# A change to a kernel

A Trainium2 kernel in Tile. Each change is traced through the code before it is run; then its result is given, and at the end why.

## The inputs

From the reference program:

~~~python
kernel_name = 'mk_adj_preln_d1_adj_768_0c56ca'
def setup_inputs(seed: int = 0):
    np.random.seed(seed)
    _w = jnp.asarray
    def _rec_inputs():
        import jax
        import jax.numpy as jnp
        _gk = jax.random.key(seed)
        x = -0.0001538 + 1 * jax.random.normal(jax.random.fold_in(_gk, 1), (128, 128, 768), jnp.float32)
        _a = jax.random.bernoulli(jax.random.fold_in(_gk, 2), 0.125, (128, 128, 128))
        _af = _a.astype(jnp.float32)
        _af = _af * jax.random.uniform(jax.random.fold_in(_gk, 3), (128, 128, 128), jnp.float32, 0.05, 0.999992)
        adj = _af
        return x, adj
    x, adj = _rec_inputs()
    def _L0_gnn_setup():
        import jax, jax.numpy as jnp
        import numpy as np
        B, N, D, H = (8, 1024, 768, 12)
        HD = D // H
        def _split_heads(x):
            b, n, _ = x.shape
            return x.reshape(b, n, H, HD).transpose(0, 2, 1, 3)
        key = jax.random.key(seed)
        ks = jax.random.split(key, 10)
        input_graph = jax.random.normal(ks[0], (B, N, D), dtype=jnp.float32)
        u = jax.random.uniform(ks[1], (B, N, N), dtype=jnp.float32)
        keep = jax.random.uniform(ks[2], (B, N, N)) < 0.15
        adj = jnp.where(keep, u, 0.0)
        s = 1.0 / np.sqrt(D)
        Wq = jax.random.normal(ks[3], (D, D), dtype=jnp.float32) * s
        bq = jnp.zeros((D,), dtype=jnp.float32)
        Wk = jax.random.normal(ks[4], (D, D), dtype=jnp.float32) * s
        bk = jnp.zeros((D,), dtype=jnp.float32)
        Wv = jax.random.normal(ks[5], (D, D), dtype=jnp.float32) * s
        bv = jnp.zeros((D,), dtype=jnp.float32)
        beta = jnp.asarray(0.1, dtype=jnp.float32)
        return {'input_graph': input_graph, 'adj': adj, 'Wq': Wq, 'bq': bq, 'Wk': Wk, 'bk': bk, 'Wv': Wv, 'bv': bv, 'beta': beta}
    _L0_gnn_all = _L0_gnn_setup()
    _L0_gnn_in = {k: v for k, v in _L0_gnn_all.items() if k in ('Wq', 'bq', 'Wk', 'bk', 'Wv', 'bv', 'beta', )}
    del _L0_gnn_all
    return {
        "x": x,
        "adj": adj,
        "L0_gnn_Wq": _L0_gnn_in["Wq"],
        "L0_gnn_bq": _L0_gnn_in["bq"],
        "L0_gnn_Wk": _L0_gnn_in["Wk"],
        "L0_gnn_bk": _L0_gnn_in["bk"],
        "L0_gnn_Wv": _L0_gnn_in["Wv"],
        "L0_gnn_bv": _L0_gnn_in["bv"],
        "L0_gnn_beta": _L0_gnn_in["beta"],
    }
~~~

## The kernel

This version passes the check below. Parts that the changes do not touch are left out, as marked.

~~~python
import math
from collections import deque
from contextlib import ExitStack
import concourse.bass as bass
import concourse.tile as tile
from concourse import mybir
from concourse.masks import make_identity
from concourse._compat import with_exitstack
F32 = mybir.dt.float32
I32 = mybir.dt.int32
U8 = mybir.dt.uint8
AF = mybir.ActivationFunctionType
ALU = mybir.AluOpType
AX = mybir.AxisListType
P = 128
HEADS = 12
GRP = 4
EPS = 1e-5
MASKED = -9000000000000000.0
SCORE_CAP = 60.0
BIAS_CAP = 20.0
SUM_CAP = 1e15
# ... lines 23 to 46 left out
PRODUCTS = (
# ... lines 48 to 57 left out
    ("S0", "T0", "a", (((0, 2), 1),)),
    ("A01", "T13", "b", (((0, 1), 1),)),
    ("A02", "T1", "c", (((0, 0), 1),)),
    ("S5", "B22", "a", (((1, 2), 1),)),
    ("S11", "T11", "b", (((1, 1), 1),)),
)
SUMS_A = (
    ("S9", "A01", "A10", 1), ("S10", "A11", "A12", 1), ("S2", "A10", "A00", -1), ("S8", "A10", "A11", 1),
    ("S6", "S2", "A02", 1), ("S3", "A00", "A01", 1), ("S7", "A01", "S10", -1), ("S14", "S7", "A02", 1),
    ("S0", "A00", "A02", -1), ("S5", "A12", "S6", -1), ("S11", "A11", "A01", -1),
)
SUMS_B = (
    ("T9", "-B01", "B12", -1), ("T2", "B01", "B02", 1), ("T2", "T2", "B22", 1), ("T10", "B10", "B12", 1),
    ("T0", "B00", "B02", 1), ("T12", "-B00", "B12", -1), ("T6", "T0", "B22", 1), ("T7", "T10", "B21", -1),
    ("T1", "T6", "B20", 1), ("T1", "T1", "B21", -1), ("T4", "T10", "B20", -1), ("T11", "B11", "B12", 1),
# ... lines 73 to 86 stand in the diff
    nc = tc.nc
    B, N, D = x.shape
    HD = D // HEADS
    NC = D // P
    NG = B // GRP
    W = GRP * N
    H2 = W // 2
    VH = D // 2
    VE = HD + 1
    ISCALE = math.sqrt(HD)
    SQ = 32
    NB = P // SQ
    QD = D // NB
    assert N == P and 2 * HD == P and B % GRP == 0 and W == 512 and NC == 6 and GRP == 4
    const = ctx.enter_context(tc.tile_pool(name="const", bufs=1))
    work = ctx.enter_context(tc.tile_pool(name="work", bufs=4))
    stat = ctx.enter_context(tc.tile_pool(name="stat", bufs=4))
    dram = ctx.enter_context(tc.tile_pool(name="dram", bufs=1, space=bass.MemoryType.DRAM))
    psum = ctx.enter_context(tc.tile_pool(name="psum", bufs=1, space=bass.MemoryType.PSUM))
    pairs = deque(psum.tile([P, 2, W], F32, name=f"pair{i}") for i in range(4))
    take, give = pairs.popleft, pairs.append
    xg, xp, A, full, biasT, vt, qk = {}, {}, {}, {}, {}, {}, {}
# ... lines 109 to 113 left out
        if (G, r) in ((0, 0), (1, 1)):
# ... lines 115 to 121 left out
    def load_x(G, r):
        home_x(G, r)
        src = x[G * GRP + 2 * r:G * GRP + 2 * r + 2].rearrange("g (b i) (a f) -> a i (g b) f", i=SQ, a=NB)
        for a in range(NB):
            nc.sync.dma_start(xp[G, r][a * SQ:(a + 1) * SQ], src[a])
    home_x(0, 0)
    for g in range(2):
        t = xg[0, g]
        for h, engine in enumerate((nc.sync, nc.scalar)):
            rows = slice(h * HD, (h + 1) * HD)
            engine.dma_start(t[rows].rearrange("p b f -> p (b f)"), x[g, rows])
    spot = 2 * RAW + 2 * D
    ident = flat(spot, spot + P)
    make_identity(nc, ident)
    mean8 = flat(spot + P, spot + 2 * P).rearrange("p (a i) -> p a i", i=SQ)
    nhalf = const.tile([P, 1], F32, name="nhalf")
# ... lines 138 to 143 stand in the diff
    nc.gpsimd.memset(seen, 0.0)
    vring = [const.tile([P, 2 * GRP, VE], F32, name=f"v{i}") for i in range(6)]
    nv = [0]
    wt = {}
    rows_of = {}
    for name, w in (("q", wq), ("k", wk), ("v", wv)):
        rows_of[name] = w.rearrange("(a c j) n -> a j c n", a=NB, j=SQ)
    def load_cols(engine, t, name, at, chunks=slice(0, NC)):
        for a in range(NB):
            engine.dma_start(t[a * SQ:(a + 1) * SQ], rows_of[name][a][:, chunks, at:at + t.shape[-1]])
    def raw_qk(u, t, parts, engines=(nc.sync, nc.sync)):
        v = t.rearrange("p (c i j n) -> p c i j n", c=NC, i=2, j=3)
        for lo, hi in parts:
            for i, name in enumerate(("q", "k")):
# ... lines 158 to 175 left out
    sequence = [(sl, n) for sl in ("qk0", "v", "qk1") for n in ORDER[sl]]
    resident = {key: const.tile([P, 7, P], F32, name=f"res_{key[0]}_{key[1]}") for key in (sequence[at] for at in RESIDENT)}
# ... lines 178 to 180 left out
    def prepare(sl):
        def home(name):
# ... lines 183 to 185 left out
            return work.tile([P, 7, P], F32, tag="T", name=f"prep_{sl}_{n}", bufs=RING)
# ... lines 187 to 195 left out
        def sums(name):
            for out, a, b, sign in SUMS_B:
                if out == name:
                    if out not in made:
                        made[out] = home(out)
                    at = [quarters(made[q]) if q in made else wt[sl, q] for q in (a.strip("-"), b)]
                    sum_to(nc.vector, quarters(made[out]), at[0], a[0] == "-", at[1], sign)
        def finish(name):
            n = [i for i, p in enumerate(PRODUCTS) if p[1] == name][0]
# ... lines 205 to 207 left out
            else:
                t, b = home(name), wt[sl, name]
                for z, c, i in ((0, 0, 0), (3, 1, 0), (4, 1, 1)):
                    nc.scalar.copy(t[:, z], b[:, c, i])
                rest(n, t, b[:, 0, 0], b[:, 0, 1], b[:, 1, 1])
        steps = []
        for group in (("T9",), ("T12",), ("T2",), ("T11",), ("B01",), ("B12",), ("B21",), ("B22",), ("T0", "T6", "T1"),
                      ("T10", "T7", "T4", "T13")):
            for name in group:
                if name[0] == "T":
                    steps.append(lambda name=name: sums(name))
# ... lines 219 to 225 stand in the diff
            G, sl, n = ring[nt[0]]
            nt[0] += 1
            t = tz[G, sl, n] = work.tile([P, 7, P], F32, tag="T", name=f"T_{G}_{sl}_{n}", bufs=RING)
            nc.sync.dma_start(t, kept[sl, n])
    raw_qk(0, flat(0, RAW), ((0, 1),), (nc.sync, nc.scalar))
    raw_qk(0, flat(0, RAW), ((1, 2),))
    load_x(0, 1)
    raw_qk(0, flat(0, RAW), ((2, 3),))
    tables = const.tile([P, 1], F32, name="tables")
    loaded = nc.scalar.activation(tables, nhalf, AF.Relu)
# ... lines 236 to 249 stand in the diff
        return st[G].rearrange("p b (h m) -> p b h m", h=2)[:, lo:hi, :, n]
    def moments_1(G, lo, hi):
        n = hi - lo
        bank = pm[G, lo, "bank"] = take()
        pm[G, lo] = bank[:, 0, 0:4 * n].rearrange("p (s b h) -> p s b h", s=2, h=2)
# ... lines 255 to 257 left out
        mean = stat.tile([P, n], F32, tag="mean", name=f"mean_{G}_{lo}", bufs=1)
        nc.vector.tensor_reduce(mean, pm[G, lo][:, 0], AX.X, ALU.add)
        d = stat.tile([P, n, 2], F32, tag="dev", name=f"dev_{G}_{lo}", bufs=1)
        nc.vector.tensor_tensor(d, halves(G, lo, hi, 1), mean[:, :, None].to_broadcast([P, n, 2]), ALU.add)
        nc.vector.tensor_tensor(d, d, d, ALU.mult)
        nc.vector.scalar_tensor_tensor(d, halves(G, lo, hi, 2), 2.0 / QD, d, op0=ALU.mult, op1=ALU.add)
        return mean, d
    def moments_2(G, lo, hi, mean, d):
# ... lines 266 to 269 left out
        ve = stat.tile([P, n], F32, tag="ve", name=f"ve_{G}_{lo}", bufs=1)
        nc.vector.tensor_reduce(ve, pm[G, lo][:, 1], AX.X, ALU.add)
        give(pm[G, lo, "bank"])
        nc.vector.tensor_scalar(ve, ve, -1.0, EPS, op0=ALU.mult, op1=ALU.add)
        r = stat.tile([P, n], F32, tag="rstd", name=f"rstd_{G}_{lo}", bufs=1)
        nc.gpsimd.tensor_tensor(r, ve, nhalf.to_broadcast([P, n]), ALU.pow)
        t = stat.tile([P, n], F32, tag="shift", name=f"shift_{G}_{lo}", bufs=1)
        shifted = nc.gpsimd.tensor_tensor(t, mean, r, ALU.mult)
        for b in range(lo, hi):
# ... lines 279 to 295 stand in the diff
        nc.vector.tensor_scalar(ve, mv[:, :, 1], EPS, None, op0=ALU.add)
        mean = stat.tile([P, GRP], F32, tag="meanrow", name=f"meanrow_{G}", bufs=1)
        nc.vector.tensor_scalar(mean, mv[:, :, 0], -1.0, None, op0=ALU.mult)
        t = stat.tile([P, 2, GRP], F32, tag="row2", name=f"row2_{G}", bufs=1)
        nc.gpsimd.tensor_tensor(t[:, 0], ve, nhalf.to_broadcast([P, GRP]), ALU.pow)
        nc.gpsimd.tensor_tensor(t[:, 1], mean, t[:, 0], ALU.mult)
        to = stat.tile([P, NB, 2, GRP], F32, tag="block2", name=f"block2_{G}", bufs=1)
        turned = dram.tile([SQ, NB, 2 * GRP], F32, name=f"turned_{G}")
        later(lambda: nc.sync.dma_start(turned.rearrange("i b s -> b i s"), t.rearrange("p s g -> p (s g)")), 5)
        later(lambda: nc.sync.dma_start(to.rearrange("p b s g -> p (b s g)"),
                                        turned.rearrange("i b s -> i (b s)")[None].to_broadcast([NB, SQ, NB * 2 * GRP])), 8)
        for g in range(GRP):
            for b in range(NB):
                rstd[G, g * NB + b], shift[G, g * NB + b] = to[:, b, 0, g:g + 1], to[:, b, 1, g:g + 1]
    def norm(G, g, lo=0, hi=NB):
# ... lines 311 to 319 left out
    def to_hT(G, r, k):
# ... lines 321 to 323 left out
    def sum_acts(G, name):
        _, a, b, sign = [row for row in SUMS_A if row[0] == name][0]
        t = full[G, name] = sbig[:, SPOT.index(name)]
        nc.vector.tensor_tensor(t, full[G, a], full[G, b], ALU.add if sign > 0 else ALU.subtract)
    def inner(G, name):
        t = full[G, name]
        e = nc.gpsimd
        e.tensor_tensor(t[:, 4:6], t[:, 1:2].to_broadcast([P, 2, P]), t[:, 0:4:3], ALU.subtract)
        e.tensor_tensor(t[:, 6], t[:, 0], t[:, 5], ALU.subtract)
        e.tensor_tensor(t[:, 7], t[:, 2], t[:, 6], ALU.subtract)
    def load_adj(G):
        t = work.tile([P, GRP, NB, SQ], F32, tag="adj", name=f"adj_{G}", bufs=1)
        src = adj[G * GRP:(G + 1) * GRP].rearrange("g (b i) (a j) -> a i (g b) j", i=SQ, a=NB)
        for a in range(NB):
            nc.sync.dma_start(t[a * SQ:(a + 1) * SQ].rearrange("p g b j -> p (g b) j"), src[a])
# ... lines 339 to 357 stand in the diff
        while len(deferred) < slots:
            deferred.append([])
        deferred[slots - 1].append(f)
    def overdue():
        if deferred:
            for f in deferred.popleft():
                f()
# ... lines 365 to 373 stand in the diff
            return t[:, i, g * N:(g + 1) * N]
        return t[:, 3 + 2 * g + i, :]
# ... lines 376 to 382 stand in the diff
        p = banks[chain].rearrange("p i (z w) -> p (i z) w", w=P)
        a = full[G, an]
        streamed = (sl, n) not in resident
        b = tz.pop((G, sl, n)) if streamed else resident[sl, n]
        acts = [a[:, z] for z in (0, 6, 4, 2, 7, 3, 5)]
        for z in range(7):
            lhs, rhs = (acts[z], b[:, z]) if sl == "v" else (b[:, z], acts[z])
            for q in range(0, P, HD):
                nc.tensor.matmul(p[q:q + HD, z, :], lhs[:, q:q + HD], rhs, start=(first and z % 4 == 0),
                                 stop=True, skip_group_check=True)
            turn()
        if streamed:
            load_T()
        yield
        for (r, j), sign in uses:
            key = (G, sl, r, j)
            op = ALU.add if sign > 0 else ALU.subtract
            if key not in qk:
                left[key] = sum(k == (r, j) for q in PRODUCTS for k, _ in q[3])
                t = qk[key] = home_qk(*key, zones=True)
                if sl == "v":
                    bias = bv_b[:, j * 2 * P:(j + 1) * 2 * P].rearrange("p (i n) -> p i n", i=2)
                    added[G] = nc.vector.tensor_tensor(t[:, 0:7:6], bias, p[:, 0:7:6], op)
                    nc.scalar.activation(t[:, 1:6], p[:, 1:6], AF.Copy, scale=float(sign))
                else:
                    oc = j + 3 * int(sl[2])
                    nc.scalar.activation(t[:, 0], p[:, 0], AF.Identity, bias=bqk[:, 0, oc:oc + 1], scale=float(sign))
                    nc.scalar.activation(t[:, 1:6], p[:, 1:6], AF.Copy, scale=float(sign))
                    opened[0] = nc.scalar.activation(t[:, 6], p[:, 6], AF.Identity, bias=bqk[:, 2, oc:oc + 1],
                                                     scale=float(sign))
            else:
                t = qk[key]
                added[G] = nc.vector.tensor_tensor(t, t, p[:, 0:7], op)
            left[key] -= 1
            if not left[key]:
                later(lambda r=r, j=j: decode(G, sl, r, j))
        if n == mine[-1]:
            give(banks.pop(chain))
        yield
    def decode(G, sl, r, j, e=nc.gpsimd):
        t = qk[G, sl, r, j]
        def twice(z):
            return t[:, z:z + 1].to_broadcast([P, 2, P])
        if sl != "v":
            e.tensor_tensor(t[:, 1:4:2], t[:, 1:4:2], twice(0), ALU.add)
            e.tensor_tensor(t[:, 2:5:2], t[:, 2:5:2], twice(1), ALU.add)
            e.tensor_tensor(t[:, 4], t[:, 4], t[:, 6], ALU.add)
            e.tensor_tensor(t[:, 5:7], t[:, 5:7], twice(2), ALU.add)
# ... lines 431 to 434 left out
            return t[:, z].rearrange("p (h d) -> p h d", d=HD)
        e.tensor_tensor(v[:, 0:2, 0:HD], heads(0), heads(3), ALU.add)
        e.tensor_tensor(t[:, 1], t[:, 1], t[:, 0], ALU.add)
        e.tensor_tensor(t[:, 2:5:2], t[:, 2:5:2], twice(1), ALU.add)
        e.tensor_tensor(v[:, 2:4, 0:HD], heads(4), heads(6), ALU.add)
# ... lines 440 to 467 stand in the diff
        if G not in sums:
            sums[G] = stat.tile([P, 6, 2, 2, 4], F32, tag="sm", name=f"sm_{G}", bufs=1)
            weighed[G] = 0
        t = sums[G][:, oc]
        nc.vector.tensor_scalar(t[:, 0, 0:n], pa[:, :, :, HD], TINY, None, op0=ALU.max)
        nc.vector.reciprocal(t[:, 1, 0:n], t[:, 0, 0:n])
        weighed[G] += 1
        if weighed[G] == 6:
            last = G == NG - 1
            if last:
                nc.vector.tensor_reduce(seen[:, 2 * NG:2 * NG + 1], sums[G][:, 3:6, :, 0], AX.XYZ, ALU.max)
            nc.vector.tensor_reduce(seen[:, G:G + 1], sums[G][:, 0:3 if last else 6].rearrange(
                "p o i r b -> p (o i r b)"), AX.X, ALU.max)
# ... lines 481 to 515 stand in the diff
        g0 = G * GRP + 2 * r
        t = xo[G, oc, r] = work.tile([P, 2, P], F32, tag="xo", name=f"xo_{G}_{oc}_{r}", bufs=3)
        nc.sync.dma_start(t, x[g0:g0 + 2, :, oc * P:(oc + 1) * P].rearrange("g n d -> n g d"))
        ps = take()
        for g in range(2):
            keys, queries = (side(G, u, r, j, i, g) for i in (1, 0))
            for i in range(2):
                h = slice(i * HD, (i + 1) * HD)
                for k in range(0, N, HD):
                    nc.tensor.matmul(ps[k:k + HD, i, g * N:(g + 1) * N], keys[h, k:k + HD], queries[h],
                                     start=True, stop=True)
        e = es[G, oc, r] = work.tile([P, 2, 2, N], F32, tag="e", name=f"e_{G}_{oc}_{r}", bufs=3)
        bias = biasT[G][:, 2 * r:2 * r + 2, :].rearrange("p g n -> p (g n)")[:, None].to_broadcast([P, 2, H2])
        e2 = e.rearrange("p i g n -> p i (g n)")
        nc.vector.scalar_tensor_tensor(e2, ps[:, :, 0:H2], SCORE_CAP * ISCALE, bias, op0=ALU.min, op1=ALU.add)
# ... lines 531 to 537 stand in the diff
            for g in range(2):
                h = 2 * oc + i
                for q in range(0, P, HD):
                    nc.tensor.matmul(pa[q:q + HD, 2 * g + i, :], es[G, oc, r][:, i, g, q:q + HD],
                                     vt[G, "v", r, h // 4][:, 4 * g + h % 4, :], start=True, stop=True)
        t = xo[G, oc, r]
        g0 = G * GRP + 2 * r
        def send():
            nc.sync.dma_start(out[g0:g0 + 2, :, oc * P:(oc + 1) * P].rearrange("g n d -> n g d"), t)
        if not late:
            weigh(G, oc, pa[:, None], o[:, None])()
            give(bank)
            nc.vector.tensor_add(t, t, o.rearrange("p (b j) d -> p b (j d)", j=2))
            send()
            return
        at = NS + 8 * (oc - 3)
        m = stat.tile([P, 2, 4], F32, tag="smhalf", name=f"sm_{G}_{oc}_{r}", bufs=3)
        nc.vector.tensor_scalar(m[:, 0], pa[:, :, HD], TINY, None, op0=ALU.max)
        nc.vector.reciprocal(m[:, 1], m[:, 0])
        for b in range(2):
            nc.scalar.activation(o[:, b], pa[:, b, 0:HD], AF.Copy, scale=m[:, 1, b:b + 1])
        nc.vector.tensor_scalar(over[:, at:at + 4], pa[:, :, HD], SUM_CAP, None, op0=ALU.is_ge)
        nc.vector.tensor_scalar(over[:, at + 4:at + 8], pa[:, :, HD], 1.0 / SUM_CAP, None, op0=ALU.is_le)
        for b in range(2, 4):
            to = t[:, b // 2, (b % 2) * HD:(b % 2 + 1) * HD]
            nc.vector.scalar_tensor_tensor(to, pa[:, b, 0:HD], m[:, 1, b:b + 1], to, op0=ALU.mult, op1=ALU.add)
# ... lines 564 to 582 stand in the diff
        for r in rows:
            for j in range(3):
                row0 = last if (r, j) == (1, 0) and sl == "qk0" else row0
                bank = take()
                p = bank[:, :, 0:H2]
                parts = (slice(0, N), slice(N, H2)) if sl == "qk0" and r == j == 0 else (slice(0, H2),)
                for at, k in [(at, k) for at in parts for k in range(3)]:
                    a, b = A[G, f"A{r}{k}"], wt[sl, f"B{k}{j}"]
                    for i in range(2):
                        for c in range(2):
                            lhs, rhs = b[:, c, i], a[:, c, at]
                            if sl == "v":
                                lhs, rhs = a[:, c, i * N:(i + 1) * N], b[:, c].rearrange("p i n -> p (i n)")
                            for q in range(0, P, HD) if sl == "qk1" else (slice(0, P),):
# ... lines 597 to 608 left out
                    if k == 2:
                        if sl == "v":
                            t = vt[G, sl, r, j] = vring[nv[0] % len(vring)]
                            nv[0] += 1
                            bias = bv_b[:, j * 2 * P:(j + 1) * 2 * P].rearrange("p (h d) -> p h d", d=HD)
                            added[G] = nc.vector.tensor_tensor(
                                t.rearrange("p (g h) e -> p g h e", g=2)[:, :, :, 0:HD],
                                bias[:, None, :, :].to_broadcast([P, 2, 4, HD]),
                                p.rearrange("p g (h d) -> p g h d", d=HD), ALU.add)
                        else:
                            t = qk[G, sl, r, j] = home_qk(G, sl, r, j)
                            oc = j + 3 * int(sl[2])
# ... lines 621 to 631 stand in the diff
    raw_v()
    nc.sync.dma_start(bv_b, bv[None, :].to_broadcast([P, D]))
    turned[0, "raw"] = load_adj(0)
    first = {}
    def rows_1(g, h):
        t = xg[0, g].rearrange("p b f -> p (b f)")
        if not h:
            first["st", g] = stat.tile([P, 2, nc.vector.BN_STATS_DIM], F32, tag="strow_0", name=f"strow0_{g}", bufs=2)
        s = first["st", g]
        with ExitStack() as behind:
            if g:
                behind.enter_context(tc.issue_after(first[("ve", "dve")[h]].ins))
            nc.vector.bn_stats(s[:, h, :], t[:, h * VH:(h + 1) * VH])
        if not h:
            return None
        mv = stat.tile([P, nc.vector.BN_AGGR_DIM], F32, tag="mvrow_0", name=f"mvrow0_{g}", bufs=2)
# ... lines 648 to 653 left out
    def rows_2(g, mv, r):
        v = xg[0, g].rearrange("p b (c j) -> p c b j", c=NC)
        for k in range(3):
            if not k:
                first["rows", g] = work.tile([P, 3, 2, P], F32, tag="e", name=f"rows_{g}", bufs=3)
# ... lines 659 to 669 left out
            give(bank)
    warm = take()
    for n in range(WARM):
        nc.tensor.matmul(warm[:, 0, 0:P], ident, ident, start=True, stop=True)
    give(warm)
# ... lines 675 to 677 left out
    got = rows_1(1, 1)
    def second():
        rows_2(1, *got)
        bank = take()
        nc.tensor.transpose(bank[:, 0, 0:2 * NC], bqk_rows, ident[0:2 * NC, 0:2 * NC])
# ... lines 683 to 690 stand in the diff
        for v in vring:
            nc.gpsimd.memset(v[:, :, HD:VE], 1.0)
    def half(step):
        if step == 0:
            for g in range(2, GRP):
                stats(0, g)
        elif step == 1:
            first["got"] = moments_1(0, 2 * NB, 4 * NB)
        else:
            first["pool"] = moments_2(0, 2 * NB, 4 * NB, *first["got"])
            for g in range(2, GRP):
                norm(0, g)
            for k in range(3):
                first["dve"] = to_hT(0, 1, k)
# ... lines 705 to 713 left out
    def add_raw(G):
        turned[G, "raw"] = load_adj(G)
    todo, steps, mom = {}, {}, []
    def then(at, f, *args):
        todo.setdefault(at, []).append(lambda: f(*args))
    def bias(G, *at):
        def go():
            if G not in steps:
                steps[G] = bias_steps(G)
            next(steps[G], None)
# ... lines 724 to 743 stand in the diff
            if prep:
                prep.popleft()()
    then(0, behind_rows, half, 0)
    then(3, half, 1)
    then(4, half, 2)
    for r in range(2):
        then(5, load_x, 1, r)
    for n in range(5, 18):
        then(n, after, step, 2)
    plain_slice(0, "qk0", todo)
    ordered = ctx.enter_context(ExitStack())
    ordered.enter_context(tc.manual_schedule())
    todo.clear()
    for g in range(GRP):
        then(g, stats, 1, g)
        then(12 + g, norm, 1, g)
    then(5, lambda: raw_qk(1, flat(0, RAW), ((0, 3),)))
    then(5, lambda: prep.extend(prepare("qk1")))
    then(8, lambda: mom.extend(moments_1(1, 0, GRP * NB)))
# ... lines 763 to 841 stand in the diff
        then((at, "post"), f, G, *args)
    slice_z(G, "qk1", todo)
    while deferred:
        overdue()
    scores_half(G, 3, 0)
    scores_half(G, 4, 1)
    attend_half(G, 4, 0, False)
    nc.vector.tensor_scalar(over[:, 0:NS], seen, SUM_CAP, None, op0=ALU.is_ge)
    attend_half(G, 3, 0, True)
    attend_half(G, 4, 1, True)
    pf = take()
    nc.tensor.matmul(pf[0:1, 0, 0:NS + 24], ones, over, start=True, stop=True)
    nc.vector.tensor_reduce(bad, pf[0:1, 0, 0:NS + 24], AX.X, ALU.max)
    ordered.close()
@with_exitstack
def general(ctx, tc, x, adj, wq, bq, wk, bk, wv, bv, beta, out):
    nc = tc.nc
    B, N, D = x.shape
    HD = D // HEADS
    NC = D // P
    VH = D // 2
    SCALE = 1.0 / math.sqrt(HD)
    const = ctx.enter_context(tc.tile_pool(name="gconst", bufs=1))
    work = ctx.enter_context(tc.tile_pool(name="gwork", bufs=2))
    psum = ctx.enter_context(tc.tile_pool(name="gpsum", bufs=1, space=bass.MemoryType.PSUM))
# ... lines 867 to 870 left out
    beta_c = const.tile([P, 1], F32, name="g_beta")
    nc.sync.dma_start(beta_c, beta[None, :].to_broadcast([P, 1]))
    with tc.For_i(0, D, P) as at:
# ... lines 874 to 884 left out
        with tc.For_i(0, B, 1) as b:
# ... lines 886 to 892 left out
            bias = work.tile([P, N], F32, tag="bias", name="g_bias")
            nc.vector.tensor_scalar(bias, a, beta_c, None, op0=ALU.mult)
            kp = work.tile([P, N], U8, tag="kp", name="g_kp")
            nc.vector.tensor_scalar(kp, a, 0.0, None, op0=ALU.is_gt)
            st = work.tile([P, 2, nc.vector.BN_STATS_DIM], F32, tag="st", name="g_st")
            for s in range(2):
                nc.vector.bn_stats(st[:, s, :], xg[:, s * VH:(s + 1) * VH])
            mv = work.tile([P, nc.vector.BN_AGGR_DIM], F32, tag="mv", name="g_mv")
# ... lines 901 to 926 left out
            for j in range(2):
# ... lines 928 to 944 left out
                pa = psum.tile([P, HD], F32, tag="pa", name=f"g_pa{j}")
# ... lines 946 to 950 left out
def kernel(**inputs):
# ... lines 952 to 958 left out
    for name in _INS:
# ... lines 960 to 962 left out
        args.append(nc.dram_tensor(f"in_{name}_dram", a.shape, _mybir.dt.from_np(a.dtype), kind="ExternalInput").ap())
    for i, (shape, dtype) in enumerate(_OUTS):
        dt = _mybir.dt.from_np(_np.dtype(dtype))
        args.append(nc.dram_tensor(f"out_{i}_dram", shape, dt, kind="ExternalOutput").ap())
# ... lines 967 to 971 left out
~~~

## The check

Each version is built for the chip and then run in the instruction-level simulator with its race detector on. The run must end, and the outputs must be finite and agree with the reference within bounds. A version can fail by a data race, a semaphore race, a deadlock, NaN or inf, wrong values, a read of memory that it has not written, or a refusal by the build. The simulator fills memory that was never written with NaN and refuses most reads of bytes that still belong to an earlier tile. Tile gives a tile its slot at its first write; tiles of one tag take their slots in the order in which the code first writes them, while other ready work may be reordered; a deadlock over slots is found when the kernel is built.

## Change 1, to the kernel above

~~~diff
--- before.py
+++ after.py
@@ -73,14 +73,13 @@
     ("T11", "T11", "B21", -1), ("T13", "B11", "B01", -1), ("T13", "T13", "T10", -1),
 )
 SC_AT = 1
-AV_AT = (3, 6, 10)
-AV_Z = (4, 8, 11)
 WARM = 13
-ZORDER = (0, 4, 2, 8, 1, 6, 5, 3, 10, 7, 13, 9, 11, 12, 14)
-QORDER = (1, 4, 0, 8, 5, 2, 10, 3, 6, 7, 13, 9, 11, 12, 14)
+ZORDER = (1, 0, 3, 5, 2, 7, 10, 6, 11, 13, 4, 9, 14, 8, 12)
+QORDER = (4, 0, 1, 8, 2, 3, 5, 6, 7, 10, 9, 11, 13, 12, 14)
+LORDER = (1, 4, 0, 8, 5, 2, 10, 3, 6, 7, 13, 9, 11, 12, 14)
 ORDER = {"qk0": ZORDER, "v": ZORDER, "qk1": QORDER}
 RING = 5
-RESIDENT = (3, 8, 12, 17, 21, 26, 30, 35, 39, 44)
+RESIDENT = (3, 7, 10, 14, 18, 22, 25, 29, 33, 37, 40, 44)
 SPOT = ("S0", "S7", "S5", "S14", "S11", "S2", "S3", "S6", "S10", "S9", "S8")
 @with_exitstack
 def direct(ctx, tc, x, adj, wq, bq, wk, bk, wv, bv, beta, out, bad):
@@ -138,6 +137,9 @@
     nc.gpsimd.memset(nhalf, -0.5)
     ones = const.tile([P, 1], F32, name="ones")
     nc.gpsimd.memset(ones, 1.0)
+    masked = const.tile([P, 1], F32, name="masked")
+    nc.gpsimd.memset(masked, MASKED)
+    beta_s = const.tile([P, 1], F32, name="beta_s")
     NS = 2 * NG + 1
     seen = const.tile([P, NS], F32, name="seen")
     over = const.tile([P, NS + 24], F32, name="over")
@@ -219,7 +221,10 @@
             for name in group[1:] + group[:1]:
                 steps.append(lambda name=name: finish(name))
         return steps
-    ring = [(G, sl, n) for G in range(1, NG) for sl, n in sequence if (sl, n) not in resident]
+    def order_of(G, sl):
+        return LORDER if G == NG - 1 and sl == "qk1" else ORDER[sl]
+    ring = [(G, sl, n) for G in range(1, NG) for sl in ("qk0", "v", "qk1") for n in order_of(G, sl)
+            if (sl, n) not in resident]
     nt = [0]
     def load_T():
         if nt[0] < len(ring):
@@ -236,14 +241,14 @@
     beta_c = const.tile([P, 1], F32, name="beta_c")
     nc.scalar.dma_start(beta_c, beta[None, :].to_broadcast([P, 1]))
     bqk = const.tile([P, 3, NC], F32, name="bqk")
-    bqk_rows = work.tile([2 * NC, P], F32, tag="o", name="bqk_rows", bufs=2)
+    bqk_rows = work.tile([2 * NC, P], F32, tag="xo", name="bqk_rows", bufs=3)
     nc.scalar.dma_start(bqk_rows[0:NC], bq.rearrange("(c p) -> c p", p=P))
     nc.scalar.dma_start(bqk_rows[NC:2 * NC], bk.rearrange("(c p) -> c p", p=P))
     bv_b = const.tile([P, D], F32, name="bv_b")
     st, pm, rstd, shift = {}, {}, {}, {}
     def stats(G, g):
         if G not in st:
-            st[G] = stat.tile([P, GRP * NB, nc.vector.BN_STATS_DIM], F32, tag="st", name=f"st_{G}", bufs=1)
+            st[G] = work.tile([P, GRP * NB, nc.vector.BN_STATS_DIM], F32, tag="xo", name=f"st_{G}", bufs=3)
         for b in range(NB):
             nc.vector.bn_stats(st[G][:, g * NB + b, :], xg[G, g][:, b, :])
     def halves(G, lo, hi, n):
@@ -279,17 +284,19 @@
             rstd[G, b], shift[G, b] = r[:, b - lo:b - lo + 1], t[:, b - lo:b - lo + 1]
         return shifted
     rows = {}
-    def load_halves(G, g):
-        for h in range(2):
-            t = rows[G, g, h] = work.tile([P, VH], F32, tag=("adj", "adjT")[h], name=f"half_{G}_{g}_{h}", bufs=1)
-            nc.sync.dma_start(t, x[G * GRP + g, :, h * VH:(h + 1) * VH])
-    def row_stats(G, g):
-        if g == 0:
+    def load_half(G, n):
+        g, h = n // 2, n % 2
+        tag, bufs = ("adj", 1) if G == 2 else ("xo", 3)
+        t = rows[G, g, h] = work.tile([P, VH], F32, tag=tag, name=f"half_{G}_{g}_{h}", bufs=bufs)
+        nc.sync.dma_start(t, x[G * GRP + g, :, h * VH:(h + 1) * VH])
+    def half_stats(G, n):
+        g, h = n // 2, n % 2
+        if n == 0:
             rows[G] = stat.tile([P, GRP, 2, nc.vector.BN_STATS_DIM], F32, tag="strow", name=f"strow_{G}", bufs=1)
             rows[G, "mv"] = stat.tile([P, GRP, nc.vector.BN_AGGR_DIM], F32, tag="mvrow", name=f"mvrow_{G}", bufs=1)
-        for h in range(2):
-            nc.vector.bn_stats(rows[G][:, g, h, :], rows[G, g, h])
-        nc.vector.bn_aggr(rows[G, "mv"][:, g, :], rows[G][:, g])
+        nc.vector.bn_stats(rows[G][:, g, h, :], rows.pop((G, g, h)))
+        if h:
+            nc.vector.bn_aggr(rows[G, "mv"][:, g, :], rows[G][:, g])
     def row_moments(G):
         mv = rows[G, "mv"]
         ve = stat.tile([P, GRP], F32, tag="verow", name=f"verow_{G}", bufs=1)
@@ -339,19 +346,17 @@
         return t
     turned = {}
     def bias_steps(G):
-        a = turned[G] = work.tile([P, GRP, N], F32, tag="adjT", name=f"adjT_{G}", bufs=1)
-        nc.vector.transpose(a, turned.pop((G, "raw")).rearrange("p g b j -> p g (b j)"))
+        raw = turned.pop((G, "raw")).rearrange("p g b j -> p g (b j)")
+        t = biasT[G] = work.tile([P, GRP, N], F32, tag="biasT", name=f"biasT_{G}", bufs=2)
+        nc.vector.transpose(t, raw)
+        nc.scalar.activation(raw, raw, AF.Square, scale=beta_s)
         yield
-        t = biasT[G] = work.tile([P, GRP, N], F32, tag="biasT", name=f"biasT_{G}", bufs=2)
-        nc.vector.memset(t, MASKED)
-        kp = work.tile([P, GRP, N], U8, tag="kp", name=f"kp_{G}", bufs=1)
-        nc.vector.tensor_scalar(kp, a, 0.0, None, op0=ALU.is_gt)
-        nc.vector.tensor_scalar(a, a, beta_c, BIAS_CAP * ISCALE, op0=ALU.mult, op1=ALU.min)
+        nc.vector.tensor_reduce(seen[:, NG + G:NG + G + 1], raw.rearrange("p g n -> p (g n)"), AX.X, ALU.max)
         yield
-        nc.vector.copy_predicated(t, kp, a)
-        nc.scalar.activation(a, a, AF.Square, scale=1.0005 * math.sqrt(SUM_CAP) / (BIAS_CAP * ISCALE))
+        nc.vector.tensor_scalar(raw, t, 0.0, 0.0, op0=ALU.is_gt, op1=ALU.is_equal)
+        nc.vector.tensor_scalar(t, t, beta_c, BIAS_CAP * ISCALE, op0=ALU.mult, op1=ALU.min)
         yield
-        nc.vector.tensor_reduce(seen[:, NG + G:NG + G + 1], a.rearrange("p g n -> p (g n)"), AX.X, ALU.max)
+        nc.vector.copy_predicated(t, raw.bitcast(I32), masked[:, :, None].to_broadcast([P, GRP, N]))
     banks, added, opened = {}, {}, {}
     between, deferred, weighing = deque(), deque(), deque()
     def later(f, slots=1):
@@ -365,9 +370,13 @@
     def turn():
         while between and next(between[0], None) is None:
             between.popleft()
+    homes = deque(const.tile([P, 7, P], F32, name=f"home{i}") for i in range(7))
+    home_of = {}
     def home_qk(G, sl, r, j, zones=False):
-        t = work.tile([P, 7, P], F32, tag="qk", name=f"{sl}_{G}_{r}_{j}", bufs=7)
+        t = home_of[G, sl, r, j] = homes.popleft()
         return t if zones else t[:, 0:4].rearrange("p (i g) n -> p i (g n)", i=2)
+    def leave(*key):
+        homes.append(home_of.pop(key))
     def side(G, u, r, j, i, g):
         t = qk[G, f"qk{u}", r, j]
         if t.shape[1] == 2:
@@ -376,7 +385,7 @@
     left = {}
     def product_z(G, sl, n):
         an, bn, chain, uses = PRODUCTS[n]
-        mine = [i for i in ORDER[sl] if PRODUCTS[i][2] == chain]
+        mine = [i for i in order_of(G, sl) if PRODUCTS[i][2] == chain]
         first = n == mine[0]
         if first:
             banks[chain] = take()
@@ -440,28 +449,31 @@
         e.tensor_tensor(v[:, 4:8, 0:HD].rearrange("p (z h) d -> p z h d", z=2),
                         t[:, 5:7].rearrange("p z (h d) -> p z h d", d=HD),
                         heads(2)[:, None].to_broadcast([P, 2, 2, HD]), ALU.add)
+        leave(G, sl, r, j)
     es, xo = {}, {}
     def load_xo(G, oc):
         t = xo[G, oc] = work.tile([P, GRP, P], F32, tag="xo", name=f"xo_{G}_{oc}", bufs=3)
         nc.sync.dma_start(t, x[G * GRP:(G + 1) * GRP, :, oc * P:(oc + 1) * P].rearrange("g n d -> n g d"))
-    def scores(G, u, order=(2, 0, 1)):
-        order = [3 * u + j for j in order]
-        ps = {oc: take() for oc in order}
-        for oc in order:
-            for g in range(GRP):
-                keys, queries = (side(G, u, g // 2, oc % 3, i, g % 2) for i in (1, 0))
-                for i in range(2):
-                    r = slice(i * HD, (i + 1) * HD)
-                    for k in range(0, N, HD):
-                        nc.tensor.matmul(ps[oc][k:k + HD, i, g * N:(g + 1) * N], keys[r, k:k + HD], queries[r],
-                                         start=True, stop=True)
-            e = work.tile([P, 2, W], F32, tag="e", name=f"e_{G}_{oc}", bufs=3)
+    masking = deque()
+    def scores(G, u, j):
+        oc = 3 * u + j
+        ps = take()
+        for g in range(GRP):
+            keys, queries = (side(G, u, g // 2, j, i, g % 2) for i in (1, 0))
             for i in range(2):
-                es[G, oc, i] = e[:, i].rearrange("p (g n) -> p g n", g=GRP)
+                r = slice(i * HD, (i + 1) * HD)
+                for k in range(0, N, HD):
+                    nc.tensor.matmul(ps[k:k + HD, i, g * N:(g + 1) * N], keys[r, k:k + HD], queries[r],
+                                     start=True, stop=True)
+        for r in range(2):
+            leave(G, f"qk{u}", r, j)
+        def mask():
+            e = es[G, oc] = work.tile([P, 2, W], F32, tag="e", name=f"e_{G}_{oc}", bufs=3)
             bias = biasT[G].rearrange("p g n -> p (g n)")[:, None].to_broadcast([P, 2, W])
-            nc.vector.scalar_tensor_tensor(e, ps[oc], SCORE_CAP * ISCALE, bias, op0=ALU.min, op1=ALU.add)
-            give(ps[oc])
+            nc.vector.scalar_tensor_tensor(e, ps, SCORE_CAP * ISCALE, bias, op0=ALU.min, op1=ALU.add)
+            give(ps)
             nc.scalar.activation(e, e, AF.Exp, scale=1.0 / ISCALE)
+        masking.append(mask)
     sums, weighed = {}, {}
     def weigh(G, oc, pa, o):
         n = pa.shape[1]
@@ -481,35 +493,40 @@
         def divide():
             for r in range(n):
                 for b in range(4):
-                    nc.scalar.activation(o[:, r, b], pa[:, r, b, 0:HD], AF.Copy, scale=t[:, 1, r, b:b + 1])
+                    nc.scalar.activation(o[:, r, b, 0:HD], pa[:, r, b, 0:HD], AF.Copy, scale=t[:, 1, r, b:b + 1])
         return divide
     def attend(G, oc):
         between.append(attend_steps(G, oc))
     def attend_steps(G, oc):
-        o = work.tile([P, 2, 4, HD], F32, tag="o", name=f"o_{G}_{oc}", bufs=2)
         pair = take()
+        e = es[G, oc]
         for r in range(2):
             pa = pair[:, r, 0:4 * VE].rearrange("p (b e) -> p b e", e=VE)
             for g in range(2):
                 for i in range(2):
                     h = 2 * oc + i
+                    k = e[:, i].rearrange("p (g n) -> p g n", g=GRP)[:, 2 * r + g]
                     for q in range(0, P, HD):
-                        nc.tensor.matmul(pa[q:q + HD, 2 * g + i, :], es[G, oc, i][:, 2 * r + g, q:q + HD],
+                        nc.tensor.matmul(pa[q:q + HD, 2 * g + i, :], k[:, q:q + HD],
                                          vt[G, "v", r, h // 4][:, 4 * g + h % 4, :], start=True, stop=True,
                                          skip_group_check=True)
-                    if r == g == i == 1:
-                        both = pair[:, :, 0:4 * VE].rearrange("p r (b e) -> p r b e", e=VE)
-                        weighing.append(lambda: (weigh(G, oc, both, o)(), give(pair)))
-                    if r + g + i < 3:
+                    if 0 < 4 * r + 2 * g + i < 7:
                         yield True
+        o = e.rearrange("p i w -> p (i w)")[:, 0:8 * VE].rearrange("p (r b e) -> p r b e", r=2, e=VE)
         t = xo[G, oc]
+        def leave_pair():
+            nc.scalar.copy(o.rearrange("p r b e -> p r (b e)"), pair[:, :, 0:4 * VE])
+            give(pair)
+            later(lambda: weigh(G, oc, o, o)(), 2)
+        weighing.append(leave_pair)
         def add():
-            nc.gpsimd.tensor_add(t, t, o.rearrange("p a (b j) d -> p (a b) (j d)", j=2))
+            nc.gpsimd.tensor_tensor(t, t.rearrange("p g (i d) -> p g i d", i=2),
+                                    o[:, :, :, 0:HD].rearrange("p r (g i) d -> p (r g) i d", i=2), ALU.add)
         def send():
             nc.sync.dma_start(out[G * GRP:(G + 1) * GRP, :, oc * P:(oc + 1) * P].rearrange("g n d -> n g d"), t)
         ends = G == NG - 1
-        later(add, 1 if ends else 2)
-        later(send, 2 if ends else 6)
+        later(add, 3)
+        later(send, 4 if ends else 6)
         yield True
     def scores_half(G, oc, r):
         u, j = oc // 3, oc % 3
@@ -531,7 +548,11 @@
         give(ps)
         nc.scalar.activation(e2, e2, AF.Exp, scale=1.0 / ISCALE)
     def attend_half(G, oc, r, late):
-        o = work.tile([P, 4, HD], F32, tag="o", name=f"o_{G}_{oc}_{r}", bufs=2)
+        if "o" not in left:
+            left["o"] = work.tile([P, 2 * NB, QD], F32, tag="x", name="o_last", bufs=1).rearrange("p m f -> p (m f)")
+            left["at"] = 0
+        o = left["o"][:, left["at"]:left["at"] + 2 * P].rearrange("p (b d) -> p b d", d=HD)
+        left["at"] += 2 * P
         bank = take()
         pa = bank[:, 0, 0:4 * VE].rearrange("p (b e) -> p b e", e=VE)
         for i in range(2):
@@ -564,19 +585,24 @@
         give(bank)
         nc.vector.tensor_add(t[:, 0], t[:, 0], o[:, 0:2].rearrange("p j d -> p (j d)"))
         send()
+    def behind_product(at, todo):
+        pending = [masking.popleft() for _ in range(len(masking))]
+        for f in todo.get(at, ()):
+            f()
+        for f in pending:
+            f()
+        while weighing:
+            weighing.popleft()()
+        overdue()
     def run(products, todo):
         for at, steps in enumerate(products):
             next(steps)
-            for f in todo.get(at, ()):
-                f()
-            while weighing:
-                weighing.popleft()()
-            overdue()
+            behind_product(at, todo)
             next(steps)
             for f in todo.get((at, "post"), ()):
                 f()
     def slice_z(G, sl, todo):
-        run([product_z(G, sl, n) for n in ORDER[sl]], todo)
+        run([product_z(G, sl, n) for n in order_of(G, sl)], todo)
     def plain_slice(G, sl, todo, rows=(0, 1)):
         n = 0
         row0 = None
@@ -621,11 +647,7 @@
                             for i in range(2):
                                 nc.scalar.activation(t[:, i, :], p[:, i, :], AF.Identity, bias=bqk[:, i, oc:oc + 1])
                         give(bank)
-                    for f in todo.get(n, ()):
-                        f()
-                    while weighing:
-                        weighing.popleft()()
-                    overdue()
+                    behind_product(n, todo)
                     for f in todo.get((n, "post"), ()):
                         f()
                     n += 1
@@ -683,8 +705,9 @@
         nc.scalar.copy(bqk[:, 0:2].rearrange("p i c -> p (i c)"), bank[:, 0, 0:2 * NC])
         give(bank)
         nc.gpsimd.tensor_tensor(bqk[:, 2], bqk[:, 1], bqk[:, 0], ALU.subtract)
+        nc.gpsimd.tensor_scalar(beta_s, beta_c, 1.0005 * math.sqrt(SUM_CAP) / BIAS_CAP, None, op0=ALU.mult)
         nc.gpsimd.tensor_scalar(beta_c, beta_c, ISCALE, None, op0=ALU.mult)
-        fold = const.tile([P, SQ], F32, name="fold")
+        fold = work.tile([P, SQ], F32, tag="xo", name="fold", bufs=3)
         with tc.issue_after(first["dve"].ins):
             nc.vector.tensor_reduce(fold, ident.rearrange("p (a i) -> p i a", i=SQ), AX.X, ALU.add)
         nc.vector.tensor_scalar(mean8, fold[:, None, :].to_broadcast([P, NB, SQ]), -0.125, None, op0=ALU.mult)
@@ -724,20 +747,20 @@
         for n in at:
             then(n, go)
     def attention(G, u, at):
-        for i, j in enumerate((2, 0, 1)):
-            then(at[i] - 3, load_xo, G, 3 * u + j)
-            then((at[i], "post"), attend, G, 3 * u + j)
+        for n, j in at:
+            then(n - 3, load_xo, G, 3 * u + j)
+            then((n, "post"), attend, G, 3 * u + j)
     def at_slots(f, G, slots):
         for at, names in slots:
             for name in names:
                 then(at, f, G, *((int(name[1]), int(name[2])) if f is to_hT else (name,)))
-    def activations(G):
-        at_slots(to_hT, G, ((1, ("A10",)), (4, ("A12",))))
-        at_slots(inner, G, ((2, ("A10",)), (5, ("A12",))))
-        at_slots(sum_acts, G, ((3, ("S8",)), (5, ("S9",)), (6, ("S2",)), (7, ("S6",)), (8, ("S10",)), (9, ("S0",)),
-                               (10, ("S3",)), (12, ("S7",))))
-    def rest_of_activations(G):
-        at_slots(sum_acts, G, ((0, ("S5",)), (6, ("S14",)), (9, ("S11",))))
+    def turn_act(G, slots):
+        for at, name in slots:
+            then(at, to_hT, G, int(name[1]), int(name[2]))
+            then(at, inner, G, name)
+    def sums_at(G, slots):
+        for at, name in slots:
+            then(at, sum_acts, G, name)
     prep = deque(prepare("qk0") + prepare("v"))
     def step(count):
         for _ in range(count):
@@ -763,79 +786,89 @@
     then(10, lambda: moments_2(1, 0, GRP * NB, *mom))
     for n in range(18):
         then(n, step, 2 - (n < 4))
-    bias(0, 9, 11, 14, 16)
-    then(12, add_raw, 1)
+    bias(0, 8, 9, 11, 13)
+    then((14, "post"), add_raw, 1)
     plain_slice(0, "v", todo)
     todo.clear()
-    then((SC_AT, "post"), scores, 0, 0)
-    attention(0, 0, (11, 13, 15))
+    for n, j in ((1, 0), (2, 1), (3, 2)):
+        then((n, "post"), scores, 0, 0, j)
+    attention(0, 0, ((11, 2), (13, 0), (15, 1)))
     for n in range(14):
         then(n, step, 2)
     then(1, halve_bias)
-    at_slots(to_hT, 1, ((2, ("A01",)), (3, ("A02",)), (9, ("A10",)), (10, ("A11",)), (11, ("A12",)), (16, ("A00",))))
-    at_slots(inner, 1, ((3, ("A01",)), (4, ("A02",)), (9, ("A10",)), (10, ("A11",)), (11, ("A12",)), (16, ("A00",))))
-    at_slots(sum_acts, 1, ((12, ("S9",)), (13, ("S8",)), (14, ("S10",)), (17, ("S2",))))
+    turn_act(1, ((2, "A01"), (3, "A02"), (9, "A10"), (10, "A11"), (11, "A12"), (16, "A00")))
+    sums_at(1, ((12, "S9"), (13, "S8"), (14, "S10"), (17, "S2")))
     bias(1, 4, 5, 6, 7)
-    for g, at in ((0, 12), (1, 15)):
-        then(at, row_stats, 2, g)
-    for g, at in ((0, 8), (1, 12), (2, 15)):
-        then(at, load_halves, 2, g)
+    for n, at in enumerate((8, 10, 12, 14, 16)):
+        then((at, "post"), load_half, 2, n)
+    for n, at in enumerate((10, 12, 14, 16)):
+        then(at, half_stats, 2, n)
     for n in range(RING):
         then(10 + n, load_T)
     plain_slice(0, "qk1", todo, (1, 0))
     for G in range(1, NG):
         more = G + 1 < NG
         todo.clear()
-        if G > 1:
-            rest_of_activations(G)
+        then(1, scores, G - 1, 1, 2)
+        then(3, scores, G - 1, 1, 0)
+        then((5, "post"), scores, G - 1, 1, 1)
+        attention(G - 1, 1, ((7, 2), (10, 0), (12, 1)))
+        if G == 1:
+            sums_at(1, ((0, "S6"), (1, "S7"), (2, "S0"), (3, "S3"), (5, "S5"), (7, "S14"), (9, "S11")))
+            then((0, "post"), load_x, 2, 0)
+            for n, at in enumerate((0, 2, 4, 6)):
+                then(at, half_stats, 2, 4 + n)
+                if n:
+                    then((at - 2, "post"), load_half, 2, 4 + n)
+            then(7, row_moments, 2)
+            then((9, "post"), add_raw, 2)
         else:
-            at_slots(sum_acts, 1, ((0, ("S3", "S6")), (2, ("S0",)), (3, ("S7",)), (5, ("S5",)), (6, ("S14",)), (9, ("S11",))))
-        for n, j in ((0, 2), (2, 0), (3, 1)):
-            then((n, "post"), scores, G - 1, 1, (j,))
-        attention(G - 1, 1, AV_Z)
-        if G == 1:
-            then(0, load_x, 2, 0)
-            then(1, row_stats, 2, 2)
-            then(1, load_halves, 2, 3)
-            then(4, row_stats, 2, 3)
-            then(5, row_moments, 2)
-            then(6, add_raw, 2)
-        elif more:
-            bias(G + 1, 3, 5, 7, 12)
+            sums_at(G, ((0, "S0"), (2, "S3"), (3, "S5"), (4, "S8"), (8, "S14"), (9, "S11")))
+            if more:
+                for g in range(2):
+                    for h in range(2):
+                        then((2 * g + h, "post"), norm, G + 1, g, 2 * h, 2 * h + 2)
+                turn_act(G + 1, ((5, "A01"), (6, "A00"), (7, "A02")))
+                then((8, "post"), load_x, G + 1, 1)
+                then((9, "post"), add_raw, G + 1)
         slice_z(G, "qk0", todo)
         todo.clear()
-        for n, j in ((0, 2), (2, 0), (3, 1)):
-            then((n, "post"), scores, G, 0, (j,))
+        then(0, scores, G, 0, 2)
+        then(2, scores, G, 0, 1)
+        then(7, scores, G, 0, 0)
         if more:
+            bias(G + 1, 0, 2, 3, 5)
             for g in range(2):
                 for h in range(2):
-                    then((2 * g + h, "post"), norm, G + 1, g, 2 * h, 2 * h + 2)
-            for g in range(2, GRP):
-                then(10 + g, norm, G + 1, g)
-            at_slots(to_hT, G + 1, ((5, ("A01",)), (6, ("A00",)), (7, ("A02",)), (14, ("A11",))))
-            at_slots(inner, G + 1, ((6, ("A01",)), (7, ("A00",)), (8, ("A02",)), (14, ("A11",))))
-            then(7, load_x, G + 1, 1)
+                    then((2 * g + h, "post"), norm, G + 1, g + (G > 1) * 2, 2 * h, 2 * h + 2)
             if G == 1:
-                bias(2, 0, 1, 3, 4)
+                turn_act(2, ((5, "A01"), (6, "A00"), (7, "A02"), (14, "A11")))
+                then((8, "post"), load_x, 2, 1)
+                for g in range(2, GRP):
+                    then((10 + g, "post"), norm, 2, g)
+            else:
+                turn_act(G + 1, ((6, "A11"),))
             if G + 2 < NG:
-                for g, at in enumerate((8, 11, 14)):
-                    then(at, row_stats, G + 2, g)
-                for g, at in enumerate((5, 8, 11, 14)):
-                    then(at, load_halves, G + 2, g)
+                for n in range(3):
+                    then((3 + n, "post"), load_half, G + 2, n)
+                for n, at in enumerate((7, 8, 9, 11, 12, 13, 14)):
+                    then(at, half_stats, G + 2, n)
+                    if n + 3 < 2 * GRP:
+                        then((at, "post"), load_half, G + 2, n + 3)
         slice_z(G, "v", todo)
         todo.clear()
         if not more:
             break
-        attention(G, 0, AV_AT)
-        activations(G + 1)
+        attention(G, 0, ((3, 2), (7, 0), (10, 1)))
+        turn_act(G + 1, ((3, "A10"), (4, "A12")))
+        sums_at(G + 1, ((5, "S9"), (6, "S2"), (7, "S6"), (9, "S10"), (11, "S7")))
         if G + 2 < NG:
-            then(2, row_stats, G + 2, 3)
+            then(0, half_stats, G + 2, 7)
             then(4, row_moments, G + 2)
-            then(5, load_x, G + 2, 0)
-            then(7, add_raw, G + 2)
+            then((6, "post"), load_x, G + 2, 0)
         slice_z(G, "qk1", todo)
     for at, f, *args in (
-        (0, load_xo, 0), (0, load_xo, 1), (0, load_xo, 2), (1, attend, 2), (4, attend, 0), (7, attend, 1),
+        (0, load_xo, 0), (0, load_xo, 1), (0, load_xo, 2), (2, attend, 2), (5, attend, 0), (8, attend, 1),
         (9, scores_half, 3, 1), (10, scores_half, 5, 0), (11, attend_half, 3, 1, False), (12, attend_half, 5, 0, False),
         (12, scores_half, 5, 1), (13, scores_half, 4, 0), (14, attend_half, 5, 1, True),
     ):
~~~

### Trace

1. Hunks in order.
   - Constants: new ZORDER and QORDER, an added LORDER, twelve RESIDENT entries instead of ten.
   - `masked` and `beta_s`: two [P,1] constants.
   - `order_of` and the streamed `ring`.
   - `bqk_rows`, `st_G` and `fold` move to tag "xo" (3 slots).
   - `load_half`/`half_stats` replace the row loads, in tag "adj" for group 2 and "xo" afterwards.
   - `bias_steps` works in `raw` and `biasT`; tags "adjT" and "kp" go.
   - `homes`: seven constant tiles, handed out and returned in Python.
   - `scores` takes one head pair and postpones its mask.
   - `attend_steps` keeps its output in the `e` tile.
   - `attend_half` uses tag "x".
   - `behind_product`, then the new slot tables.

2. Space. Gone: adjT 2048 B, kp 512, two "o" slots 4096, st 384, fold 128, together 7168 B. Added: two resident tiles of 7·128·4 = 3584 B, together 7168 B, plus two tiny constants. The homes replace seven "qk" slots of the same size. Growth is tens of bytes.

3. Homes: can `homes.popleft()` meet an empty deque? Plain qk0 takes 6 of 7. In plain qk1, `scores(0,0,0)` at (1,post) returns two before the first take at n=2; the rest return at 2 and 3, and six qk1 homes follow. In slice_z qk0 one home is free at product 0, and scores(G-1,1,2) at slot 1 returns two before that product's second `next`. Later returns are at 3 and 5. The exact fit depends on the `uses` of products 0 to 9, which are left out. In v, slot 0 already returns two before any take, and `decode` returns the v homes. No overdraw shows in the printed lines.

4. Is every decode recorded before its scores? ZORDER ends 8, 12, and product 12 uses only (0,0). So (0,2) and (1,2) are complete by index 13 and decoded by slot 14, before scores(G,0,2) at v slot 0. The (0,0) decode comes in slot 0's `overdue()`, before scores j=0 at 7. QORDER ends 13, 12, 14: (1,1) decodes at the next slot 0, ahead of j=1 at (5,post). This closes. LORDER is the old QORDER, so the last group's half scores keep their order.

5. Attention. `attend_steps` yields at indices 1 to 6, so the seventh turn of product n+1 appends `leave_pair` and queues `add` with 3. In the same `behind_product`, `leave_pair` runs and queues `weigh` with 2; `overdue()` then pops the first list. Thus copy at n+1, weigh at n+2, add at n+3: the divided values exist before the add. The copy overwrites `e` only after the last matmul reading it, a tracked write after read. It fills 2·4·65 = 520 of 1024 floats, all written by the matmuls in PSUM, and ScalarE may read PSUM.

6. The add: `t` is [P,4,128], the inputs [P,4,2,64]. In `o` the stride of r is 260 and of g 130, so `(r g)` merges; `i` steps 65 and has to stay separate. Element order agrees, 512 each, and GpSimd reads SBUF only. Does the builder accept an output viewed with one dimension fewer? The Trainium skill does not say, and no printed line decides it. It is a residual risk of refusal.

7. "e" slots. Group G-1's second half masks at qk0 slots 2, 4, 6; attends follow 7, 10, 12, and adds land at 10, 13 and v slot 0. Group G's masks at v 1, 3, 8 find free slots. Its adds land at qk1 6, 10, 13, before the next qk0 slot 2. In the last group the adds fall at 5, 8, 11, and the half scores allocate at (9,post), (10,post), (12,post): one slot is free each time. The fourth, at 13, follows attend_half at 11.

8. "xo" slots. bqk_rows, st_0 and fold are read out during start-up, so st_1 has a slot. A middle trip: xo(G-1,5), (G-1,3), (G-1,4) are sent at qk0 13, v 1, v 3, and `load_half` 0 to 2 come at v (3,post), (4,post), (5,post). Stats 0 to 4 at 7, 8, 9, 11, 12 each precede loads 3 to 7 at the same post. load_xo at qk1 0 takes half 5's slot, read at 13; half 7 is read at qk1 0 and its slot serves slot 7's load. In the last group, sends at 6, 9 and 12 precede the half allocations at (9,post), (10,post), (12,post). No circular wait appears.

9. "adj" (one slot). raw 0 is last read at v 13, and add_raw 1 is (14,post). raw 1 ends at qk1 7, and half 0 loads at (8,post). Loads stay one behind stats through half 7 at qk0 6; add_raw 2 is (9,post). Later, raw 2 ends at v 5, before raw 3. biasT has two slots: biasT_2 starts at v 0, after the final mask of group 0 in qk0 slot 6.

10. Bias arithmetic. The transpose goes to `t`, the square of `raw` feeds `seen`, then `raw` becomes 1.0 where t>0 is false. Bitcast to int32, that is nonzero, so `copy_predicated` puts MASKED there. `beta_s` is written from `beta_c` before `beta_c` is scaled. With beta 0.1 the square is near 2.5e10, below SUM_CAP. The bias needs four `go` calls: 8, 9, 11, 13 for group 0 and four later. `o_last` has 2·4·192 = 1536 columns for six halves of 256. All close.

11. PSUM: `mask` holds a pair one slot longer, as at qk0 slot 6. Four pairs exist; whether three chains are open there depends on the left-out products. Likewise `sbig` has one place per S name: S9 for G+1 at qk1 slot 5 must follow group G's reader. The shown rows agree: S0 is read at qk1 index 9 and rewritten at qk0 0, S5 at 12 and 3, S11 at 14 and 9. The rest cannot be settled.

12. DRAM ring: `order_of` gives the same order to `ring` and `product_z`, and RESIDENT only changes membership. `T` keeps five slots.

13. No fault follows from the printed lines. The riskiest new access is the output written back into `e`; `later(lambda: weigh(G, oc, o, o)(), 2)` ahead of `later(add, 3)` orders it, and the tile's reads guard the copy. What remains is a refusal over the add's shapes or an empty pair deque (H), or a sum rewritten too early (F). The forecast is that the version passes.

Verdict before the run: it passes the check (chance of passing: 64 in 100).

### Result

The version passed the check. It also gave the right result on a Trainium2 chip.

## Why change 1 passed

A near version deadlocked:

~~~text
DeadlockException: Deadlock detected!
Tile adj_1_716 (needed by I-717, InstDMACopy from kernel.py::345) is waiting for a slot of tag 'adj' of pool 'work' (bufs=1); all of that tag's slots are held by adj_0_168.
Tile prep_qk1_1_784 (needed by I-785, InstTensorScalarPtr from kernel.py::175) is waiting for a slot of tag 'T' of pool 'work' (bufs=5); all of that tag's slots are held by prep_qk1_0_772, prep_v_11_713, prep_v_3_698, prep_v_7_700, prep_v_8_711.
If the tiles on a line above must be live at the same time, raise bufs= for their tag or give some of them another tag.
  line 1000, in kernel: with _tile.TileContext(nc) as tc:
~~~

From that version to this one:

~~~diff
--- before.py
+++ after.py
@@ -526,6 +526,6 @@
             nc.sync.dma_start(out[G * GRP:(G + 1) * GRP, :, oc * P:(oc + 1) * P].rearrange("g n d -> n g d"), t)
         ends = G == NG - 1
-        later(add, 2 if ends else 3)
-        later(send, 3 if ends else 6)
+        later(add, 3)
+        later(send, 4 if ends else 6)
         yield True
     def scores_half(G, oc, r):
@@ -787,6 +787,6 @@
     for n in range(18):
         then(n, step, 2 - (n < 4))
-    bias(0, 9, 11, 14, 16)
-    then(12, add_raw, 1)
+    bias(0, 8, 9, 11, 13)
+    then((14, "post"), add_raw, 1)
     plain_slice(0, "v", todo)
     todo.clear()
~~~

The tightest place is tag "adj", which has `bufs=1`. The new `bias_steps` drops the `adjT` copy and keeps working in `raw`: the third call writes the flags into it, and the fourth reads them through `raw.bitcast(I32)`. `adj_0` therefore stays live until the fourth call.

Here `bias(0, 8, 9, 11, 13)` makes that call at slot 13, and `then((14, "post"), add_raw, 1)` loads `adj_1` only afterwards.

The near version had `bias(0, 9, 11, 14, 16)` with `then(12, add_raw, 1)`. Two calls on `adj_0` thus came after the load that needed its only slot. The message names that pair: `adj_1_716`, needed by the DMA I-717, waits for the slot held by `adj_0_168`.

Two rules meet here: a slot is free only after the old tile's last access, as the message shows, and inside `tc.manual_schedule()` an instruction that has to wait holds up everything written after it on its engine. The message's second line, about tag "T" and `prep_qk1_1_784`, is likely part of the same deadlock; no printed line of this change alters that ring's size.

The kernel before the change also had `then(12, add_raw, 1)` with `bias(0, 9, 11, 14, 16)`. What protected it was `nc.vector.transpose(a, turned.pop((G, "raw"))...)` at slot 9: that was the raw tile's last access, and every later step used `adjT`.

The trace in hindsight. Step 9 decided it: "raw 0 is last read at v 13, and add_raw 1 is (14,post)". Step 13 instead named the output written into `e` as the riskiest access; the near run failed on "adj".

Step 7 is false in "one slot is free each time". The adds fall at 5, 8 and 11, and the half attends at (11,post) and (12,post) come before the third allocation. So two, one and three "e" slots are free at (9,post), (10,post) and (12,post).

The pass settles step 6's doubt whether the builder takes the add's shapes, and for this run the empty deque and early sum rewrite of step 13. Steps 3 and 11 rested partly on left-out products.

To carry over. When a change drops a copy and works on in the loaded tile of a one-slot tag, find the tile's new last access and check that the next load of that tag comes after it in code order.
